# A change to a kernel

A Trainium2 kernel in raw Bass. Each change is traced through the code before it is run; then its result is given, and at the end why.

## The inputs

The reference program's inputs, by name, type and shape:

~~~text
x: float32 [32, 64, 256]
ctx_1024: float32 [32, 1601, 256]
mask_BxSxS2_ik1: int32 [32, 64, 1601]
L0_xattn_Wq: float32 [256, 256]
L0_xattn_bq: float32 [256]
L0_xattn_Wk: float32 [256, 256]
L0_xattn_bk: float32 [256]
L0_xattn_Wv: float32 [256, 256]
L0_xattn_bv: float32 [256]
L0_attn_Wq: float32 [256, 256]
L0_attn_bq: float32 [256]
L0_attn_Wk: float32 [256, 256]
L0_attn_bk: float32 [256]
L0_attn_Wv: float32 [256, 256]
L0_attn_bv: float32 [256]
L0_attn_Wo: float32 [256, 256]
L0_attn_bo: float32 [256]
L0_attn_dp_w1: float32 [256, 128]
L0_attn_dp_b1: float32 [128]
L0_attn_ln_g: float32 [128]
L0_attn_ln_b: float32 [128]
L0_attn_dp_w2: float32 [128, 1]
L0_attn_dp_b2: float32 [1]
L0_attn_g_w1: float32 [1, 16]
L0_attn_g_b1: float32 [16]
L0_attn_g_w2: float32 [16, 1]
L0_attn_g_b2: float32 [1]
L0_ffn_wqkv: float32 [24, 256]
L0_ffn_w1: float32 [8, 1408, 256]
L0_ffn_w2: float32 [8, 256, 704]
~~~

## The kernel

This version passes the check below. Parts that the changes do not touch are left out, as marked.

~~~python
from contextlib import ExitStack
import numpy as np
import concourse.bass as bass
from concourse import mybir
F32 = mybir.dt.float32
BF16 = mybir.dt.bfloat16
F16 = mybir.dt.float16
I32 = mybir.dt.int32
U32 = mybir.dt.uint32
ALU = mybir.AluOpType
ACT = mybir.ActivationFunctionType
AX = mybir.AxisListType
P = 128
B, S, D = 32, 64, 256
NK = 1601
H, DH = 16, 16
E, F, TOP = 8, 704, 2
DC = D // P
TOK = B * S
TILES = TOK // P
KT = -(-NK // P)
# ... lines 22 to 25 left out
OUT = [2 * PW * p for p in range(PAIRS)]
WHOLE = PAIRS - 1
LIFT = 6.0
VW = DH + 1
# ... lines 30 to 41 left out
CH = 512
NCH = TOK // CH
NEWTON = 15
UH = H // 2
CT = CH // P
AUGR = 64 + 3 * H
KPROJ = DC * KC
STRIP = 2 * DH
STACK = 3 * STRIP
ST = 256
NT = (TOP * TOK + E * (ST - 1)) // ST
NH = NT * ST // P
NR = TOP * TILES * E
UN = FT // 2
# ... lines 56 to 62 stand in the diff
VU = -(-KT // 2)
MUNITS = 2 * PAIRS
# ... lines 65 to 78 left out
    for at, (kind, n, banks) in enumerate(uses):
# ... lines 80 to 94 left out
def program(nc, a, out):
    with ExitStack() as ctx:
        def sb(name, shape, dt=F32):
            return ctx.enter_context(nc.sbuf_tensor(name, shape, dt))
        def sem(name):
            return ctx.enter_context(nc.semaphore(name))
        score = ctx.enter_context(nc.psum_tensor("score", [P, 4, 512], F32))
# ... lines 102 to 122 left out
            def step(ins):
                ins.then_inc(s_newton, 1)
                chain[0] = chain[0] + 1
                dve.wait_ge(s_newton, chain[0])
# ... lines 127 to 135 left out
        with ExitStack() as c1:
# ... lines 137 to 217 left out
            def strip(r, c):
                at = STRIP * ((r + c % 2) % 4)
                return slice(at, at + STRIP)
            with nc.Block() as block:
                @block.sync
                def _(sp):
                    sp.dma_start(x_all[:], a["x"].rearrange("(t p) d -> p t d", p=P)).then_inc(x_in, 16)
                    for dst, src in CONSTS:
                        sp.dma_start(dst, src).then_inc(consts_in, 16)
# ... lines 227 to 236 left out
                    def stack_queries(b, j):
                        sp.wait_ge(qb_ready, 2 * b + 2)
                        for r in range(4):
                            for z, src in enumerate((qh, ql, qh)):
                                sp.dma_start(qst[STRIP * z:STRIP * z + STRIP, j].rearrange("p (t r) q -> p t r q", t=DC)[:, :, r],
                                             src[STRIP * r:STRIP * r + STRIP, j].rearrange("p t a q -> p t (a q)")).then_inc(qst_in[j], 16)
# ... lines 243 to 247 left out
                    def stack_keys(b, part):
                        sp.wait_ge(k_kept, KPROJ * b + (KPROJ // 2 if part == 0 else KPROJ))
                        after(sp, st_done, KT * b + (KSPLIT + 1 - KT if part == 0 else 0))
                        for r in range(4):
                            for z, src in enumerate((kh, kh, kl)):
                                for c in (2 * part, 2 * part + 1):
                                    cols = slice(KW * c, min(KW * c + KW, NK))
                                    sp.dma_start(kst[STRIP * z:STRIP * z + STRIP].rearrange("p (t r) k -> p t r k", t=DC)[:, :, r, cols],
                                                 src[strip(r, c), :, cols]).then_inc(stacked[part], 16)
# ... lines 257 to 272 left out
                def _(pool):
                    def add(i):
# ... lines 275 to 316 left out
                def _(dve):
# ... lines 318 to 351 left out
                    def keep_vh(b, j, u):
                        n = KROWS[2 * u]
                        tiles = min(2, KT - 2 * u)
# ... lines 355 to 358 left out
                    def keep_vl(b, j, u):
                        n = KROWS[2 * u]
                        tiles = min(2, KT - 2 * u)
# ... lines 362 to 370 left out
                    def normalize(b, i, j):
                        dve.wait_ge(pv_done, b * KT + KT)
                        if j == 0:
                            after(dve, att_done, i)
                        rows = slice(S * j, S * j + S)
                        for jj in range(2):
                            q = slice(S * jj, S * jj + S)
                            two = o_acc[q, 0:OUT[WHOLE]].rearrange("q (p z w) -> q p z w", z=2, w=PW)
                            one = o_acc[q, OUT[WHOLE]:OUT[WHOLE] + PW]
                            head = slice(DH * jj, DH * jj + DH)
                            dve.tensor_copy(ohigh[q, 0:WHOLE], two[:, :, 0, head]).then_inc(rs_done, 1)
                            dve.tensor_copy(osum[rows, WHOLE, jj], one[:, head]).then_inc(osum_done, 1)
                            dve.reciprocal(rs[rows, 0:WHOLE, jj], two[:, :, 0, 2 * DH]).then_inc(osum_done, 1)
                            dve.reciprocal(rs[rows, WHOLE:PAIRS, jj], one[:, 2 * DH:PW]).then_inc(osum_done, 1)
                        dve.wait_ge(rs_done, b * 2 + 2)
                        for jj in range(2):
                            q = slice(S * jj, S * jj + S)
                            two = o_acc[q, 0:OUT[WHOLE]].rearrange("q (p z w) -> q p z w", z=2, w=PW)
                            dve.tensor_tensor(osum[rows, 0:WHOLE, jj], ohigh[q, 0:WHOLE], two[:, :, 1, DH * jj:DH * jj + DH], ALU.add).then_inc(osum_done, 1)
                    def maxima(b, j, n):
# ... lines 391 to 393 left out
                        dve.tensor_tensor_reduce(junk[:, n % 2], ring[:, 0:2, 0:KW],
                                                 mbias[:, 2 * KW * half:2 * KW * half + 2 * KW].rearrange("p (c k) -> p c k", c=2),
                                                 1.0, -3e38, ALU.add, ALU.max, mx[:, p, half:half + 1]).then_inc(m_read, 1)
                    def shift(b):
                        dve.wait_ge(m_read, b * MUNITS + MUNITS)
                        after(dve, mt_done, b)
                        dve.tensor_reduce(m8[:], mx[:], AX.X, ALU.max).then_inc(m8_done, 1)
                    def spread_shift(b):
                        dve.wait_ge(mt_done, b + 1)
                        rows = slice(64, 64 + PAIRS)
                        dve.scalar_tensor_tensor(qaug[rows], mt_ps.unsqueeze(1).to_broadcast([PAIRS, PAIRS, P]), MOST,
                                                 sel_m[rows].unsqueeze(2).to_broadcast([PAIRS, PAIRS, P]),
                                                 ALU.min, ALU.mult).then_inc(qaug_ready, 1)
                    def prepare_mask(b, i, j):
# ... lines 408 to 410 left out
                        dve.tensor_scalar(mbias[:, 0:NK], msk[:], 1, -BIG, ALU.is_equal, ALU.mult).then_inc(mask_ready, 1)
# ... lines 412 to 430 left out
                    dve.wait_ge(q_kept, DC * NCH)
# ... lines 432 to 435 left out
                def _(act):
# ... lines 437 to 451 left out
                    for n in range(NCH):
                        for t in range(n * (CH // P), (n + 1) * (CH // P)):
                            at = P * t - CH * n
# ... lines 455 to 485 left out
                def _(pe):
# ... lines 487 to 566 left out
                    def values(b, j, kt):
# ... lines 568 to 572 left out
                        for p in range(PAIRS):
                            high, low = ph[0:n, u, p, :], pl[0:n, u, p, :]
                            at, vv, last = OUT[p], v[0:n, j, kt, p], kt == KT - 1
# ... lines 576 to 587 left out
                    def period(b, i, j, do_a, do_b):
                        nb, ni, nj = b + 1, i + j, 1 - j
                        for kind, n in PE_ORDER:
# ... lines 591 to 594 left out
                            elif kind == "K" and do_b:
                                project_k(nb, nj, n)
                            elif kind == "M" and do_b:
                                max_scores(nb, ni, nj, n)
                            elif kind == "V" and do_b:
                                project_v(nb, nj, n)
                            elif kind == "T" and do_b:
# ... lines 602 to 605 left out
                    pe.wait_ge(q_kept, DC * NCH)
                    periods(pe, period)
        with ExitStack() as c2:
            def sb2(name, shape, dt=F32):
# ... lines 610 to 615 stand in the diff
                wq2, wk2, wo2 = (sb3(n, [P, DC, D]) for n in ("wq2", "wk2", "wo2"))
                wvd = sb3("wvd", [P, DC, D + DP])
# ... lines 618 to 644 left out
                CONSTS2 = [(wq2[:], a["aWq"]), (wk2[:], a["aWk"]), (bq2[:], a["abq"]), (bk2[:], a["abk"])]
                CONSTS3 = [(wvd[:, :, 0:D], a["aWv"]), (wvd[:, :, D:D + DP], a["dp_w1"])]
# ... lines 647 to 653 stand in the diff
                N_CONSTS2, N_CONSTS3 = 16 * len(CONSTS2), 16 * len(CONSTS3)
                consts2_in, consts3_in = sem("consts2_in"), sem("consts3_in")
# ... lines 656 to 671 left out
                bo_added, ao_turned, aoT_ready, wo_done, x3_ready = (
                    sem(n) for n in ("bo_added", "ao_turned", "aoT_ready", "wo_done", "x3_ready"))
                r_done, mixed_kept = sem("router_done"), sem("mixed_kept")
# ... lines 675 to 681 stand in the diff
                    return [t - lag] if 0 <= t - lag < TILES else []
                def late(t, lag):
# ... lines 684 to 690 stand in the diff
                with nc.Block() as block:
                    @block.sync
                    def _(sp):
                        for dst, src in CONSTS2:
                            sp.dma_start(dst, src).then_inc(consts2_in, 16)
                        for dst, src in CONSTS3:
                            sp.dma_start(dst, src).then_inc(consts3_in, 16)
# ... lines 698 to 717 left out
                        for n in range(NCH):
                            part = slice(CH * n, CH * n + CH)
                            sp.wait_ge(x3_ready, CT * n + CT)
# ... lines 721 to 726 left out
                    def _(pool):
                        def low_weights(n):
                            k = n % PIECES
                            pool.wait_ge(ws_high, n + 1)
                            pool.tensor_tensor(w_parts[k][:, 1], w_whole[k][:], w_parts[k][:, 0], ALU.subtract).then_inc(ws_low, 1)
                        def queries(t):
                            pool.wait_ge(q2_kept, DC * (t // CT) + DC)
                            after(pool, st2_done, 2 * (t - 1))
                            for z in range(2):
                                pool.tensor_tensor(qb[:, t % 2, z], q2[:, z, :, P * t:P * t + P].unsqueeze(2).to_broadcast([P, DC, 2, P]),
                                                   sel_p[:].unsqueeze(1).unsqueeze(3).to_broadcast([P, DC, 2, P]), ALU.mult).then_inc(qb_ready, 1)
# ... lines 738 to 741 left out
                        pool.tensor_tensor(x_all[:], x_all[:], bo2[:].unsqueeze(1).to_broadcast([P, TILES, D]), ALU.add).then_inc(bo_added, 1)
# ... lines 743 to 753 left out
                    def _(dve):
# ... lines 755 to 763 left out
                        def stats(t, z):
                            dve.bn_stats(ln_st[:, t, :], x_all[:, t, :]).then_inc(st3[z], 1)
# ... lines 766 to 771 left out
                        def normalize(t, z):
                            dve.tensor_scalar(ao[:, t, :], x_all[:, t, :], ln_mv[:, t, 0:1], ln_y[:, t:t + 1],
                                              ALU.subtract, ALU.mult).then_inc(xn3[z], 1)
                        count = [0]
                        def step(ins):
                            ins.then_inc(d_step, 1)
                            count[0] += 1
                            dve.wait_ge(d_step, count[0])
                        def over_tiles(w, n):
                            return w[:].unsqueeze(1).to_broadcast([P, CT, n])
                        def gate_moments(n):
                            first, end = CT * n, CT * n + CT
                            dve.wait_ge(vd_kept, end)
                            for t in range(first, end):
                                dve.bn_stats(ln_st[:, t, :], hd[:, t]).then_inc(hd_st, 1)
                            dve.wait_ge(hd_st, end)
                            for t in range(first, end):
                                dve.bn_aggr(ln_mv[:, t, :], ln_st[:, t, :]).then_inc(hd_mv, 1)
                            dve.wait_ge(hd_mv, end)
                            newton(first, CT)
                        def gate_hidden(n):
                            first, end = CT * n, CT * n + CT
                            for t in range(first, end):
                                dve.tensor_scalar(hd[:, t], hd[:, t], ln_mv[:, t, 0:1], ln_y[:, t:t + 1],
                                                  ALU.subtract, ALU.mult).then_inc(hd_norm, 1)
                            dve.wait_ge(hd_norm, end)
                            h = hd[:, first:end]
                            step(dve.tensor_tensor(h, h, over_tiles(lng, DP), ALU.mult))
                            dve.tensor_tensor(h, h, over_tiles(lnb, DP), ALU.add).then_inc(hd_ready, 1)
                        def gate_drift(n):
                            dve.wait_ge(hd_gelu, n + 1)
                            step(dve.tensor_tensor(hg[:], hg[:], over_tiles(w2d, DP), ALU.mult))
                            step(dve.tensor_reduce(drift[:, 0], hg[:], AX.X, ALU.add))
                            step(dve.tensor_scalar(drift[:, 1], drift[:, 0], b2d[:, 0:1], None, ALU.add))
                            step(dve.tensor_tensor(pre[:, 0], over_tiles(gw1, GW), drift[:, 1].unsqueeze(2).to_broadcast([P, CT, GW]), ALU.mult))
                            dve.tensor_tensor(pre[:, 0], pre[:, 0], over_tiles(gb1, GW), ALU.add).then_inc(pre_ready, 1)
                        def gate_sum(n):
                            dve.wait_ge(pre_gelu, n + 1)
                            step(dve.tensor_tensor(gin[:], pre[:, 1], over_tiles(gw2, GW), ALU.mult))
                            dve.tensor_reduce(gate[:, 0], gin[:], AX.X, ALU.add).then_inc(gin_ready, 1)
                        def gate_values(n):
                            dve.wait_ge(gate_ready, n + 1)
                            dve.wait_ge(clear_done, 4)
                            after(dve, pv2_done, CT * (n - 1))
                            for b in range(2):
                                rows = slice(64 * b, 64 * b + 64)
                                dve.tensor_tensor(v2[rows, n % 2, :, :, b, 0:DH], vb[rows, CT * n:CT * n + CT].rearrange("p t (h d) -> p t h d", h=H),
                                                  gate[rows, 1].unsqueeze(2).unsqueeze(3).to_broadcast([S, CT, H, DH]), ALU.mult).then_inc(v2_ready, 1)
# ... lines 820 to 830 left out
                        for n in range(NCH):
                            for m in range(DC):
                                cols = slice(CH * n, CH * n + CH)
                                for z, (high, kept, dst, bias) in enumerate(((q2h_kept, q2_kept, q2, bq2), (k2h_kept, k2_kept, k2, bk2))):
                                    dve.wait_ge(high, n * DC + m + 1)
                                    dve.scalar_tensor_tensor(dst[:, 1, m, cols], q_bank(z, m), bias[:, m:m + 1], dst[:, 0, m, cols],
                                                             ALU.add, ALU.subtract).then_inc(kept, 1)
# ... lines 838 to 842 left out
                            for t in range(CT * n, CT * n + CT):
                                dve.wait_ge(vd_done, t + 1)
                                dve.tensor_tensor(vb[:, t], out2[t % 2][:, 0:D], bv2[:], ALU.add)
                                dve.tensor_tensor(hd[:, t], out2[t % 2][:, D:D + DP], b1d[:], ALU.add).then_inc(vd_kept, 1)
# ... lines 847 to 850 left out
                        def maxima(t):
                            dve.wait_ge(s2_done, 2 * t + 2)
                            dve.tensor_reduce(m16[:], score[:, 0:2].rearrange("p r (h k) -> p (r h) k", k=S), AX.X, ALU.max).then_inc(m16_done, 1)
                        def spread(t):
# ... lines 855 to 857 left out
                            dve.tensor_tensor(aug2[64:AUGR, t % 2], score[64:AUGR, 0, 0:S].unsqueeze(1).to_broadcast([rows, H, S]),
                                              sel16[64:AUGR].unsqueeze(2).to_broadcast([rows, H, S]), ALU.mult).then_inc(aug2_ready, 1)
                        def outputs(t):
                            dve.wait_ge(pv2_done, t + 1)
                            o = ring[0:S, 0:2, 0:UH * 2 * VW].rearrange("q g (h b w) -> q g h b w", h=UH, b=2)
                            dve.reciprocal(rs2[:], o[:, :, :, :, DH]).then_inc(rs2_done, 1)
                            dve.wait_ge(rs2_done, t + 1)
                            for b in range(2):
                                dve.tensor_tensor(ao[64 * b:64 * b + 64, t, :].rearrange("q (g h d) -> q g h d", g=2, h=UH), o[:, :, :, b, 0:DH],
                                                  rs2[:, :, :, b].unsqueeze(3).to_broadcast([S, 2, UH, DH]), ALU.mult).then_inc(ao_ready, 1)
                        def add_out(t):
                            if t == 0:
                                dve.wait_ge(bo_added, 1)
                            dve.wait_ge(wo_done, t + 1)
                            dve.tensor_tensor(x_all[:, t, :], x_all[:, t, :], o_acc[:, D:2 * D], ALU.add).then_inc(x3_ready, 1)
# ... lines 873 to 911 stand in the diff
                            act.wait_ge(turned[z], t + 1 + (z and 1 - t % 2))
                            src = proj[:, D * (t % 2):D * (t % 2) + D] if z else score[:, t % 2, 0:D]
                            act.activation(qt_all[:, :, P * t:P * t + P], src.rearrange("p (c k) -> p c k", c=DC), ACT.Copy).then_inc(xnT_ready[z], 1)
# ... lines 915 to 923 left out
                        for n in range(NCH):
                            for m in range(DC):
                                for z, (done, kept, dst, bias) in enumerate(((q2_done, q2h_kept, q2, bq2), (k2_done, k2h_kept, k2, bk2))):
                                    act.wait_ge(done, n * DC + m + 1)
                                    act.activation(dst[:, 0, m, CH * n:CH * n + CH], q_bank(z, m), ACT.Identity, bias=bias[:, m:m + 1]).then_inc(kept, 1)
                            if n + 1 < NCH:
                                for t in range(CT * (n + 1), CT * (n + 2)):
                                    keep_turned(t, 0)
                            for k in range(EARLY_W // NCH):
                                high_weights(EARLY_W // NCH * n + k)
# ... lines 934 to 941 left out
                            act.activation(gate[:, 1], gate[:, 0], ACT.Tanh, bias=gb2[:, 0:1]).then_inc(gate_ready, 1)
# ... lines 943 to 948 stand in the diff
                                act.wait_ge(st2_done, 2 * u + 2)
                                after(act, pv2_done, u - 1)
                                act.activation(pT2[:, u % 2], score[:, 2:4].rearrange("p r (h q) -> p (r h) q", q=S), ACT.Exp, scale=0.25).then_inc(exp2_done, 1)
                            for u in tiles(t, 2):
# ... lines 953 to 960 stand in the diff
                                elif at == 3:
                                    gelu_drift(n + 1)
# ... lines 963 to 968 stand in the diff
                            pe.wait_ge(xn3[0], t + 1)
# ... lines 970 to 976 left out
                        for n in range(NCH):
                            pe.wait_ge(xnT_ready[0], CT * (n + 1))
                            for m in range(DC):
                                for z, (w, done, kept) in enumerate(((wq2, q2_done, q2_kept), (wk2, k2_done, k2_kept))):
# ... lines 981 to 984 left out
                                    mm.then_inc(done, 1)
# ... lines 986 to 996 left out
                        def strips(high):
                            for c in range(DC):
                                for bank in range(2):
                                    at = STRIP * (2 * high + bank)
# ... lines 1001 to 1041 left out
                        def values2(t):
# ... lines 1043 to 1045 left out
                            for h in range(H):
                                at = 2 * VW * (h % UH)
# ... lines 1048 to 1051 left out
                        def turn_out(t):
                            pe.wait_ge(ao_ready, 2 * t + 2)
                            after(pe, x3_ready, t)
                            for c in range(DC):
                                mm = pe.transpose(o_acc[:, P * c:P * c + P], ao[:, t, P * c:P * c + P], ident[:])
                            mm.then_inc(ao_turned, 1)
                        def project_out(t):
                            pe.wait_ge(aoT_ready, t + 1)
                            for c in range(DC):
                                mm = pe.matmul(o_acc[:, D:2 * D], aoT[:, t % 2, c, :], wo2[:, c, :], start=(c == 0), stop=(c == DC - 1), skip_group_check=True)
                            mm.then_inc(wo_done, 1)
# ... lines 1063 to 1068 left out
                        def route(t):
                            pe.wait_ge(xnT_ready[1], t + 1)
                            after(pe, mixed_kept, t - t % 2)
                            at = 3 * E * (t % 2)
                            for c in range(DC):
                                mm = pe.matmul(score[:, 1, at:at + 3 * E], qt_all[:, c, P * t:P * t + P], wr[:, c, :],
                                               start=(c == 0), stop=(c == DC - 1), skip_group_check=True)
                            mm.then_inc(r_done, 1)
# ... lines 1077 to 1099 stand in the diff
            upper = c2.enter_context(nc.sbuf_tensor("upper", [P, P], BF16))
            ones16 = c2.enter_context(nc.sbuf_tensor("ones16", [P, P], BF16))
# ... lines 1102 to 1115 stand in the diff
            t88 = c2.enter_context(nc.sbuf_tensor("t88", [P, E, E], F32))
            rank = c2.enter_context(nc.sbuf_tensor("rank", [P, TOP * TILES, E], F32))
            slot = c2.enter_context(nc.sbuf_tensor("slot", [P, 3, TOP * TILES], F32))
            sloti = c2.enter_context(nc.sbuf_tensor("sloti", [P, 3, TOP * TILES], I32))
# ... lines 1120 to 1122 left out
            sval = c2.enter_context(nc.sbuf_tensor("sval", [P, TOP, TILES], F32))
            vals = c2.enter_context(nc.sbuf_tensor("vals", [P, 3, TOP * TILES], F16))
            hot_hi = c2.enter_context(nc.sbuf_tensor("hot_hi", [P, TOP * TILES, NH], F16))
            hot_lo = c2.enter_context(nc.sbuf_tensor("hot_lo", [P, TOP * TILES, P], F16))
            hot_v = c2.enter_context(nc.sbuf_tensor("hot_v", [P, TOP * TILES, 3, NH], F16))
            away = c2.enter_context(nc.sbuf_tensor("away", [P, NH], F32))
            from_row = c2.enter_context(nc.sbuf_tensor("from_row", [P, NH], U32))
            to_row = c2.enter_context(nc.sbuf_tensor("to_row", [P, NH], U32))
# ... lines 1131 to 1137 left out
            hep = c2.enter_context(nc.sbuf_tensor("hep", [P, 2, 2, FT, ST], F16))
            ys = c2.enter_context(nc.sbuf_tensor("ys", [P, 2, 2, D], F32))
# ... lines 1140 to 1149 stand in the diff
            ag_done, sil_done, he_done, heh_ready, hel_ready, y_done, y_kept, sc_done = (
                sem(n) for n in ("ag_done", "sil_done", "he_done", "heh_ready", "hel_ready", "y_done", "y_kept", "rows_added"))
            out_done = sem("out_done")
# ... lines 1153 to 1159 stand in the diff
                                     (vals[:, 0], a["ids"])):
                        sp.dma_start(dst, src).then_inc(iota_in, 16)
# ... lines 1162 to 1175 left out
                    sp.wait_ge(te_ready, 1)
# ... lines 1177 to 1183 left out
                def _(pool):
# ... lines 1185 to 1190 left out
                    def scatter(i):
                        pool.wait_ge(y_kept, 2 * i + 2)
                        after(pool, sc_done, 32 * i)
                        for half in range(2):
                            h = 2 * i + half
                            pool.indirect_dma_start(acc_d, bass.IndirectOffsetOnAxis(ap=to_row[:, h:h + 1], axis=0),
                                                    ys[:, i % 2, half, :], None, compute_op=ALU.add).then_inc(sc_done, 16)
                    pool.wait_ge(rows_ready, 1)
                    pool.wait_ge(xn_stored, 16 * NCH)
                    for i in range(2):
                        gather(i)
                    pool.wait_ge(acc_stored, 16 * (NCH + 1))
# ... lines 1203 to 1209 left out
                def _(dve):
                    dve.memset(he[:], 0.0).then_inc(he_clear, 1)
                    count = [0]
                    def step(ins):
# ... lines 1214 to 1245 stand in the diff
                        step(dve.scalar_tensor_tensor(sval[:, 1], sc2[:, :, 1], VSCALE, sc2[:, :, 3], ALU.mult, ALU.mult))
                        flat = sval[:].rearrange("p k t -> p (k t)")
                        step(dve.tensor_copy(vals[:, 1], flat))
                        step(dve.tensor_tensor(vals[:, 2], flat, vals[:, 1], ALU.subtract))
                    def place():
                        dve.wait_ge(rank_done, 1)
                        step(dve.tensor_scalar(cnt[:, 0], proj[:, NR:NR + E], float(ST - 1), None, ALU.add))
                        step(dve.tensor_scalar(cnt[:, 1], cnt[:, 0], ST.bit_length() - 1, None, ALU.logical_shift_right))
                        step(dve.tensor_scalar(tcount[:, 0], cnt[:, 1], 1.0, None, ALU.max))
                        step(dve.tensor_tensor(t88[:], tri8[:], tcount[:, 0].unsqueeze(1).to_broadcast([P, E, E]), ALU.mult))
                        step(dve.tensor_reduce(tcount[:, 1], t88[:], AX.X, ALU.add))
                        step(dve.tensor_scalar(tcount[:, 2], tcount[:, 1], float(ST), None, ALU.mult))
                        hot = pick[:].rearrange("p k t e -> p (k t) e")
                        step(dve.tensor_tensor(rank[:], proj[:, 0:NR].rearrange("p (n e) -> p n e", e=E),
                                               tcount[:, 2].unsqueeze(1).to_broadcast([P, TOP * TILES, E]), ALU.add))
# ... lines 1261 to 1268 left out
                        for n in range(HOT):
# ... lines 1270 to 1273 left out
                            dve.tensor_tensor(hot_v[:, part], hot_hi[:, part].unsqueeze(2).to_broadcast([P, size, 3, NH]),
                                              vals[:, :, part].rearrange("p v n -> p n v").unsqueeze(3).to_broadcast([P, size, 3, NH]),
                                              ALU.mult).then_inc(hot_ready, 1)
# ... lines 1277 to 1279 left out
                        dve.tensor_scalar(tei[:], tef[:], -1.0, None, ALU.add).then_inc(te_ready, 1)
                        dve.wait_ge(inv_done, 1)
# ... lines 1282 to 1286 left out
                        dve.tensor_tensor(wslot[:], s_ps[:, 0, 2 * NH:3 * NH], wslot[:], ALU.add).then_inc(rows_ready, 1)
                    def low_product(i, u):
# ... lines 1289 to 1292 left out
                        dve.tensor_tensor(hep[:, i % 2, 1, 2 * u:2 * u + 2].rearrange("p t q -> p (t q)"), he[:, g % 2],
                                          hep[:, i % 2, 0, 2 * u:2 * u + 2].rearrange("p t q -> p (t q)"), ALU.subtract).then_inc(hel_ready, 1)
                    def low_rows(i):
                        dve.wait_ge(xh_ready, i + 1)
                        dve.tensor_tensor(xp[:, i % 2, 1].rearrange("p c q -> p (c q)"), out2[i % 2][:, :],
                                          xp[:, i % 2, 0].rearrange("p c q -> p (c q)"), ALU.subtract).then_inc(xl_ready, 1)
                    def gates(i, u):
# ... lines 1300 to 1303 left out
                        if u < UN - 1:
                            dve.tensor_tensor(he[:, g % 2], sil[:, g % 2], score[:, b + 1, :], ALU.mult).then_inc(he_done, 1)
                        else:
                            dve.tensor_tensor(he[:, g % 2, 0:ST], sil[:, g % 2, 0:ST], score[:, b + 1, 0:ST], ALU.mult)
                            dve.tensor_tensor(he[0:64, g % 2, ST:2 * ST], sil[0:64, g % 2, ST:2 * ST], score[0:64, b, ST:2 * ST],
                                              ALU.mult).then_inc(he_done, 1)
                    def keep_y(i):
                        dve.wait_ge(y_done, i + 1)
                        after(dve, sc_done, 32 * (i - 1))
                        for half in range(2):
# ... lines 1314 to 1320 stand in the diff
                    for i in range(NT):
                        gates(i, 0)
# ... lines 1323 to 1335 left out
                def _(act):
# ... lines 1337 to 1351 left out
                    def high_product(i, u):
                        g = UN * i + u
                        act.wait_ge(he_done, g + 1)
# ... lines 1355 to 1365 stand in the diff
                    high_rows(0)
# ... lines 1367 to 1373 left out
                def _(pe):
# ... lines 1375 to 1381 left out
                    def up(i, u):
# ... lines 1383 to 1385 left out
                        for bank, part, block in blocks if u < UN - 1 else blocks[0:3]:
                            at = slice(ST * part, ST * part + ST)
                            for c in range(DC):
                                for z, y in PARTS:
                                    mm = pe.matmul(score[:, 2 * (g % 2) + bank, at], w1p[:, i % 2, c, z, P * block:P * block + P], xp[:, i % 2, y, c, :],
                                                   start=(c == 0 and z == y), stop=(c == DC - 1 and z == 1), skip_group_check=True)
                        mm.then_inc(ag_done, 1)
                    def down(i):
# ... lines 1394 to 1396 left out
                        for half in range(2):
                            for p in range(FT):
                                w = FROWS[p]
                                for z, y in PARTS:
# ... lines 1401 to 1407 stand in the diff
                    mm.then_inc(tot_done, 1)
                    pe.matmul(proj[:, 0:NR], upper[:], pick[:].rearrange("p k t e -> p (k t e)"), start=True, stop=False, skip_group_check=True)
                    pe.wait_ge(tot_kept, 1)
                    for n in range(TOP):
                        mm = pe.matmul(proj[:, 0:NR + E], totb[:, n], before[:, n], start=False, stop=(n == TOP - 1), skip_group_check=True)
                    mm.then_inc(rank_done, 1)
                    size = TOP * TILES // HOT
                    for n in range(TOP * TILES):
                        if n % size == 0:
                            pe.wait_ge(hot_ready, n // size + 1)
                        mm = pe.matmul(s_ps[:, 0, 0:3 * NH], hot_lo[:, n], hot_v[:, n].rearrange("p v h -> p (v h)"),
                                       start=(n == 0), stop=(n == TOP * TILES - 1))
                    mm.then_inc(inv_done, 1)
                    turn_rows(0)
                    pe.wait_ge(rows_ready, 1)
# ... lines 1423 to 1454 left out
    before = np.concatenate([earlier, run[:, None] % E == np.arange(E)], 1).reshape(TOP, P, NR + E).transpose(1, 0, 2)
# ... lines 1456 to 1490 left out
~~~

## The check

Each version is built for the chip and then run in the instruction-level simulator with its race detector on. The run must end, and the outputs must be finite and agree with the reference within bounds. A version can fail by a data race, a semaphore race, a deadlock, NaN or inf, wrong values, a read of memory that it has not written, or a refusal by the build. The simulator fills memory that was never written with NaN and refuses most reads of bytes that still belong to an earlier tile. The race detector takes semaphore waits and drains, with what follows from them, as order. Queue order serves between TensorE's matmuls and transposes, except in the row-tile case below; on another engine it does not order a compute instruction's write after an earlier compute instruction's read, whatever the distance. It also counts as data races, when nothing orders them, two engines on one PSUM bank and 32-partition quadrant, reads included; two matmuls from different row tiles of one tiling mode into one bank and quadrant; and two Pool instructions in which different Q7 cores both read or both write the same 16 partitions, the cores being counted from each operand's start partition. A wait on an engine's compute instruction covers its earlier compute instructions. Most reads of SBUF or PSUM bytes last written under another tensor's name are refused, padding included.

## Change 1, to the kernel above

~~~diff
--- before.py
+++ after.py
@@ -56,7 +56,7 @@
 VSCALE = 1024.0
 WP = 2 * F
 HOT = 4
-N_IOTA = 16 * 10
+N_IOTA = 16 * 9
 KW = -(-NK // (4 * DC)) * DC
 NKP = KC * KW
 KUNITS = [(c + 2 * half, t) for half in range(2) for t in range(DC) for c in range(2)]
@@ -610,6 +610,17 @@
                 return c2.enter_context(nc.sbuf_tensor(name, shape, dt))
             wr = sb2("wr", [P, DC, 3 * E])
             mixed = sb2("mixed", [P, TILES, 3 * E])
+            iota8 = sb2("iota8", [P, E], F32)
+            lg = sb2("lg", [P, TILES, E], F32)
+            pr = sb2("pr", [P, TILES, E, E], F32)
+            red = sb2("red", [P, 2, TILES, E], F32)
+            top = sb2("top", [P, TILES, 8], F32)
+            tix = sb2("tix", [P, TILES, 8], U32)
+            tif = sb2("tif", [P, TILES, TOP], F32)
+            sc2 = sb2("sc2", [P, TILES, 4], F32)
+            pick = sb2("pick", [P, TOP, TILES, E], BF16)
+            soft_in, soft_out, sc_in, sc_out, pick_ready = (
+                sem(n) for n in ("soft_in", "soft_out", "sc_in", "sc_out", "pick_ready"))
             with ExitStack() as c3:
                 def sb3(name, shape, dt=F32):
                     return c3.enter_context(nc.sbuf_tensor(name, shape, dt))
@@ -647,7 +658,7 @@
                 CONSTS3 += [(t[:], a[n].partition_broadcast(P)) for t, n in ((bv2, "abv"), (b1d, "dp_b1"), (bo2, "abo"))]
                 CONSTS3 += [(sel_p[:], a["sel_p"]), (same_q[:], a["same_q"]), (causal[:], a["causal"]), (kcst[:], a["kcst"]),
                             (sel16[64:AUGR], a["sel16"]), (aug2[0:S, 0], a["delta16"]), (aug2[0:S, 1], a["delta16"]),
-                            (wo2[:], a["aWo"]), (wr[:], a["wqkvT"])]
+                            (wo2[:], a["aWo"]), (wr[:], a["wqkvT"]), (iota8[:], a["iota8"].partition_broadcast(P))]
                 CONSTS3 += [(t[:], a[n].partition_broadcast(P)) for t, n in (
                     (lng, "ln_g"), (lnb, "ln_b"), (w2d, "dp_w2"),
                     (gw1, "g_w1"), (gb1, "g_b1"), (gw2, "g_w2"), (b2d, "dp_b2"), (gb2, "g_b2"))]
@@ -675,7 +686,7 @@
                 out2 = (proj, o_acc)
                 N_W = E * PIECES
                 EARLY_W = 8
-                LAST = TILES + 7
+                LAST = TILES + 6
                 def q_bank(z, m):
                     return ring[:, z] if m == 0 else score[:, 2 + z]
                 def tiles(t, lag):
@@ -684,7 +695,7 @@
                     n, half = divmod(t - lag - CT, CT)
                     return [CT * n + 2 * half, CT * n + 2 * half + 1] if 0 <= n < NCH and half < 2 else []
                 def routed(t):
-                    done = [u for v in range(t) for u in late(v, 5)]
+                    done = [u for v in range(t) for u in late(v, 4)]
                     return len(done)
                 def shifts():
                     return range(-1, LAST)
@@ -873,39 +884,73 @@
                         def keep_mixed(t):
                             dve.wait_ge(r_done, t + 2)
                             dve.tensor_copy(mixed[:, t:t + 2].rearrange("p t e -> p (t e)"), score[:, 1, 0:2 * 3 * E]).then_inc(mixed_kept, 2)
+                        q3, k3, v3 = (mixed[:, :, E * n:E * n + E] for n in range(3))
+                        def chunk_tiles(n):
+                            return slice(CT * n, CT * n + CT)
+                        def mix(n):
+                            at = chunk_tiles(n)
+                            dve.wait_ge(mixed_kept, CT * n + CT)
+                            step(dve.tensor_tensor(pr[:, at], q3[:, at].unsqueeze(3).to_broadcast([P, CT, E, E]),
+                                                   k3[:, at].unsqueeze(2).to_broadcast([P, CT, E, E]), ALU.mult))
+                            step(dve.tensor_reduce(red[:, 0, at], pr[:, at], AX.X, ALU.max))
+                            dve.tensor_tensor(pr[:, at], pr[:, at], red[:, 0, at].unsqueeze(3).to_broadcast([P, CT, E, E]),
+                                              ALU.subtract).then_inc(soft_in, 1)
+                        def choose(n):
+                            at = chunk_tiles(n)
+                            dve.wait_ge(soft_out, n + 1)
+                            step(dve.tensor_reduce(red[:, 0, at], pr[:, at], AX.X, ALU.add))
+                            step(dve.reciprocal(red[:, 1, at], red[:, 0, at]))
+                            step(dve.tensor_tensor(pr[:, at], pr[:, at], v3[:, at].unsqueeze(2).to_broadcast([P, CT, E, E]), ALU.mult))
+                            step(dve.tensor_reduce(red[:, 0, at], pr[:, at], AX.X, ALU.add))
+                            step(dve.tensor_tensor(lg[:, at], red[:, 0, at], red[:, 1, at], ALU.mult))
+                            for t in range(CT * n, CT * n + CT):
+                                op = dve.max(top[:, t, :], lg[:, t, :])
+                            step(op)
+                            dve.tensor_tensor(sc2[:, at, 0], top[:, at, 1], top[:, at, 0], ALU.subtract).then_inc(sc_in, 1)
+                            for t in range(CT * n, CT * n + CT):
+                                op = dve.max_index(tix[:, t, :], top[:, t, :], lg[:, t, :])
+                            step(op)
+                            step(dve.tensor_copy(tif[:, at], tix[:, at, 0:TOP]))
+                            for k in range(TOP):
+                                dve.tensor_tensor(pick[:, k, at], iota8[:].unsqueeze(1).to_broadcast([P, CT, E]),
+                                                  tif[:, at, k].unsqueeze(2).to_broadcast([P, CT, E]), ALU.is_equal).then_inc(pick_ready, 1)
                         for t in shifts():
                             n, at = divmod(t, CT)
+                            for u in tiles(t, 3):
+                                add_out(u)
                             for u in tiles(t, -1):
                                 maxima(u)
+                            for u in tiles(t, 3):
+                                dve.wait_ge(x3_ready, u + 1)
+                                stats(u, 1)
                             if t == -1:
                                 gate_sum(0)
+                            if at == 0 and n < NCH:
+                                gate_values(n)
+                            if at == 2 and 0 <= n < NCH - 1:
+                                gate_drift(n + 1)
+                            if at == 3 and 0 < n <= NCH:
+                                for u in range(CT * (n - 1), CT * n):
+                                    normalize(u, 1)
                             for u in tiles(t, -1):
                                 spread(u)
-                            for u in late(t, 5)[0:1]:
+                            for u in late(t, 4)[0:1]:
                                 keep_mixed(u)
-                            if at == 0 and n < NCH:
-                                gate_values(n)
                             for u in tiles(t, 1):
                                 outputs(u)
-                            for u in tiles(t, 3):
-                                add_out(u)
-                                dve.wait_ge(x3_ready, u + 1)
-                                stats(u, 1)
-                            if 0 <= n < NCH - 1:
-                                if at == 0:
-                                    gate_moments(n + 1)
-                                elif at == 1:
-                                    gate_hidden(n + 1)
-                                elif at == 2:
-                                    gate_drift(n + 1)
-                                else:
-                                    gate_sum(n + 1)
-                            if at == CT - 1 and 0 < n <= NCH:
+                            if at == 0 and 0 <= n < NCH - 1:
+                                gate_moments(n + 1)
+                            if at == 1 and 0 <= n < NCH - 1:
+                                gate_hidden(n + 1)
+                            if at == 1 and n >= 2:
+                                mix(n - 2)
+                            if at == 2 and 0 < n <= NCH:
                                 moments(1, CT * (n - 1), CT * n)
-                                normalize(CT * (n - 1), 1)
-                                normalize(CT * (n - 1) + 1, 1)
-                                normalize(CT * (n - 1) + 2, 1)
-                                normalize(CT * (n - 1) + 3, 1)
+                            if at == 3 and 0 <= n < NCH - 1:
+                                gate_sum(n + 1)
+                            if at == 3 and n >= 2:
+                                choose(n - 2)
+                        choose(NCH - 1)
                     @block.scalar
                     def _(act):
                         def keep_turned(t, z):
@@ -943,6 +988,13 @@
                         gelu_hidden(0)
                         gelu_drift(0)
                         tanh_gate(0)
+                        def soften(n):
+                            act.wait_ge(soft_in, n + 1)
+                            flat = pr[:, CT * n:CT * n + CT].rearrange("p t e j -> p (t e j)")
+                            act.activation(flat, flat, ACT.Exp).then_inc(soft_out, 1)
+                        def weigh(n):
+                            act.wait_ge(sc_in, n + 1)
+                            act.activation(sc2[:, CT * n:CT * n + CT, 1], sc2[:, CT * n:CT * n + CT, 0], ACT.Exp).then_inc(sc_out, 1)
                         for t in shifts():
                             n, at = divmod(t, CT)
                             for u in tiles(t, 0):
@@ -953,8 +1005,12 @@
                                 act.wait_ge(ao_turned, u + 1)
                                 after(act, wo_done, u - 1)
                                 act.activation(aoT[:, u % 2], o_acc[:, 0:D].rearrange("p (c k) -> p c k", c=DC), ACT.Copy).then_inc(aoT_ready, 1)
-                            for u in late(t, 4):
+                            for u in late(t, 3):
                                 keep_turned(u, 1)
+                            if at == 2 and n >= 2:
+                                soften(n - 2)
+                            if at == 0 and n >= 3:
+                                weigh(n - 3)
                             if 0 <= n < NCH - 1:
                                 if at == 2:
                                     gelu_hidden(n + 1)
@@ -963,6 +1019,8 @@
                                     tanh_gate(n + 1)
                             for u in tiles(t, 0):
                                 high_weights(EARLY_W + u)
+                        soften(NCH - 1)
+                        weigh(NCH - 1)
                     @block.tensor
                     def _(pe):
                         def turn_x(t):
@@ -1077,23 +1135,22 @@
                         pe.wait_ge(k2_kept, DC * NCH)
                         pe.wait_ge(vd_kept, TILES)
                         for t in shifts():
+                            for u in tiles(t, 3):
+                                project_out(u)
                             for u in tiles(t, 0):
                                 scores2_t(u)
-                            for u in tiles(t, 3):
-                                project_out(u)
                             for u in tiles(t, -1):
                                 scores2(u)
+                            for u in tiles(t, 2):
+                                turn_out(u)
                             for u in tiles(t, 1):
                                 values2(u)
                             for u in tiles(t, -1):
                                 turn_maxima2(u)
-                            for u in late(t, 5):
+                            for u in late(t, 4):
                                 route(u)
-                            for u in tiles(t, 2):
-                                turn_out(u)
-                            for u in late(t, 4):
+                            for u in late(t, 3):
                                 turn_late(u)
-            iota8 = c2.enter_context(nc.sbuf_tensor("iota8", [P, E], F32))
             iota_lo = c2.enter_context(nc.sbuf_tensor("iota_lo", [P, P], F32))
             iota_hi = c2.enter_context(nc.sbuf_tensor("iota_hi", [P, NH], F32))
             iota_t = c2.enter_context(nc.sbuf_tensor("iota_t", [1, NT], F32))
@@ -1102,14 +1159,6 @@
             before = c2.enter_context(nc.sbuf_tensor("before", [P, TOP, NR + E], BF16))
             tri8 = c2.enter_context(nc.sbuf_tensor("tri8", [P, E, E], F32))
             spare = c2.enter_context(nc.sbuf_tensor("spare", [P, NH], F32))
-            lg = c2.enter_context(nc.sbuf_tensor("lg", [P, TILES, E], F32))
-            pr = c2.enter_context(nc.sbuf_tensor("pr", [P, TILES, E, E], F32))
-            red = c2.enter_context(nc.sbuf_tensor("red", [P, 2, TILES, E], F32))
-            top = c2.enter_context(nc.sbuf_tensor("top", [P, TILES, 8], F32))
-            tix = c2.enter_context(nc.sbuf_tensor("tix", [P, TILES, 8], U32))
-            tif = c2.enter_context(nc.sbuf_tensor("tif", [P, TILES, TOP], F32))
-            sc2 = c2.enter_context(nc.sbuf_tensor("sc2", [P, TILES, 4], F32))
-            pick = c2.enter_context(nc.sbuf_tensor("pick", [P, TOP, TILES, E], BF16))
             totb = c2.enter_context(nc.sbuf_tensor("totb", [P, TOP, P], BF16))
             cnt = c2.enter_context(nc.sbuf_tensor("cnt", [P, 2, E], I32))
             tcount = c2.enter_context(nc.sbuf_tensor("tcount", [P, 3, E], F32))
@@ -1140,10 +1189,9 @@
             iota_in = sem("iota_in")
             w1_in, w2_in = ([sem(f"{n}{j}") for j in range(2)] for n in ("w1_in", "w2_in"))
             he_clear = sem("he_clear")
-            rt, soft_in, soft_out, sc_in, sc_out = (
-                sem(n) for n in ("router_step", "soft_in", "soft_out", "sc_in", "sc_out"))
-            pick_ready, tot_done, tot_kept, rank_done, te_ready, hot_ready, inv_done, rows_ready = (
-                sem(n) for n in ("pick_ready", "totals_done", "totals_kept", "rank_done", "tile_expert_ready",
+            rt = sem("router_step")
+            tot_done, tot_kept, rank_done, te_ready, hot_ready, inv_done, rows_ready = (
+                sem(n) for n in ("totals_done", "totals_kept", "rank_done", "tile_expert_ready",
                                  "hot_ready", "slots_inverted", "rows_ready"))
             xg_in, xt_done, xh_ready, xl_ready = ([sem(f"rows_in{j}") for j in range(3)], sem("rows_turned"),
                                                   sem("rows_high_ready"), sem("rows_low_ready"))
@@ -1153,7 +1201,7 @@
             with nc.Block() as block:
                 @block.sync
                 def _(sp):
-                    for dst, src in ((iota8[:], a["iota8"].partition_broadcast(P)), (iota_lo[:], a["iota_lo"].partition_broadcast(P)),
+                    for dst, src in ((iota_lo[:], a["iota_lo"].partition_broadcast(P)),
                                      (iota_hi[:], a["iota_hi"].partition_broadcast(P)), (iota_t[:], a["iota_t"]),
                                      (upper[:], a["upper"]), (ones16[:], a["ones16"]), (before[:], a["before"]),
                                      (tri8[:], a["tri8"].partition_broadcast(P)), (spare[:], a["spare"]),
@@ -1214,32 +1262,8 @@
                         ins.then_inc(rt, 1)
                         count[0] += 1
                         dve.wait_ge(rt, count[0])
-                    q, k, v3 = (mixed[:, :, E * n:E * n + E] for n in range(3))
-                    def route():
-                        step(dve.tensor_tensor(pr[:], q.unsqueeze(3).to_broadcast([P, TILES, E, E]),
-                                               k.unsqueeze(2).to_broadcast([P, TILES, E, E]), ALU.mult))
-                        step(dve.tensor_reduce(red[:, 0], pr[:], AX.X, ALU.max))
-                        dve.tensor_tensor(pr[:], pr[:], red[:, 0].unsqueeze(3).to_broadcast([P, TILES, E, E]), ALU.subtract).then_inc(soft_in, 1)
-                        dve.wait_ge(soft_out, 1)
-                        step(dve.tensor_reduce(red[:, 0], pr[:], AX.X, ALU.add))
-                        step(dve.reciprocal(red[:, 1], red[:, 0]))
-                        step(dve.tensor_tensor(pr[:], pr[:], v3.unsqueeze(2).to_broadcast([P, TILES, E, E]), ALU.mult))
-                        step(dve.tensor_reduce(red[:, 0], pr[:], AX.X, ALU.add))
-                        step(dve.tensor_tensor(lg[:], red[:, 0], red[:, 1], ALU.mult))
-                        for t in range(TILES):
-                            op = dve.max(top[:, t, :], lg[:, t, :])
-                        step(op)
-                        dve.tensor_tensor(sc2[:, :, 0], top[:, :, 1], top[:, :, 0], ALU.subtract).then_inc(sc_in, 1)
-                        for t in range(TILES):
-                            op = dve.max_index(tix[:, t, :], top[:, t, :], lg[:, t, :])
-                        step(op)
-                        step(dve.tensor_copy(tif[:], tix[:, :, 0:TOP]))
-                        dve.wait_ge(iota_in, N_IOTA)
-                        for n in range(TOP):
-                            dve.tensor_tensor(pick[:, n], iota8[:].unsqueeze(1).to_broadcast([P, TILES, E]),
-                                              tif[:, :, n].unsqueeze(2).to_broadcast([P, TILES, E]), ALU.is_equal).then_inc(pick_ready, 1)
                     def weigh_slots():
-                        dve.wait_ge(sc_out, 1)
+                        dve.wait_ge(sc_out, NCH)
                         step(dve.tensor_scalar(sc2[:, :, 2], sc2[:, :, 1], 1.0, None, ALU.add))
                         step(dve.reciprocal(sc2[:, :, 3], sc2[:, :, 2]))
                         dve.tensor_scalar(sval[:, 0], sc2[:, :, 3], VSCALE, None, ALU.mult)
@@ -1314,7 +1338,7 @@
                             h = 2 * i + half
                             dve.tensor_scalar(ys[:, i % 2, half, :], s_ps[:, i % 2, D * half:D * half + D], wslot[:, h:h + 1],
                                               1.0 / (VSCALE * WSCALE * WSCALE), ALU.mult, ALU.mult).then_inc(y_kept, 1)
-                    route()
+                    dve.wait_ge(iota_in, N_IOTA)
                     weigh_slots()
                     place()
                     low_rows(0)
@@ -1355,11 +1379,6 @@
                         if u == 0:
                             after(act, y_done, i - 1)
                         act.activation(hep[:, i % 2, 0, 2 * u:2 * u + 2].rearrange("p t q -> p (t q)"), he[:, g % 2], ACT.Copy).then_inc(heh_ready, 1)
-                    act.wait_ge(soft_in, 1)
-                    flat = pr[:].rearrange("p t e j -> p (t e j)")
-                    act.activation(flat, flat, ACT.Exp).then_inc(soft_out, 1)
-                    act.wait_ge(sc_in, 1)
-                    act.activation(sc2[:, :, 1], sc2[:, :, 0], ACT.Exp).then_inc(sc_out, 1)
                     act.wait_ge(tot_done, 1)
                     act.activation(totb[:].rearrange("p k q -> p (k q)"), o_acc[:, 0:TOP * P], ACT.Copy).then_inc(tot_kept, 1)
                     act.wait_ge(he_clear, 1)
@@ -1401,7 +1420,7 @@
                                     mm = pe.matmul(s_ps[:, i % 2, D * half:D * half + D], hep[0:w, i % 2, z, p, P * half:P * half + P], w2p[0:w, i % 2, y, p, :],
                                                    start=(p == 0 and z == y), stop=(p == FT - 1 and z == 1), skip_group_check=True)
                         mm.then_inc(y_done, 1)
-                    pe.wait_ge(pick_ready, TOP)
+                    pe.wait_ge(pick_ready, TOP * NCH)
                     for n in range(TOP):
                         mm = pe.matmul(o_acc[:, P * n:P * n + P], pick[:, n].rearrange("p t e -> p (t e)"), ones16[:],
                                        start=True, stop=True, skip_group_check=True)
~~~

### Trace

1. The diff in order:
- `N_IOTA` goes from 16\*10 to 16\*9.
- `iota8`, `lg`, `pr`, `red`, `top`, `tix`, `tif`, `sc2`, `pick` and five semaphores move ahead of the `c3` stack.
- `CONSTS3` gains the `iota8` load.
- `LAST` becomes TILES+6, and `routed` uses lag 4.
- The DVE of the attention block gains `mix` and `choose` per chunk, and its shift order changes.
- ACT gains `soften` and `weigh`; `keep_turned(u, 1)` moves to lag 3.
- PE order changes: `project_out` comes first, `route` moves to lag 4, `turn_late` to lag 3.
- The last block drops the `iota8` load, `route()` and two ACT activations. DVE gets a bare `iota_in` wait, `weigh_slots` waits for `sc_out` of NCH, and PE waits for `pick_ready` of TOP\*NCH.

2. Loads. The old list of `iota_in` had ten entries: `iota8`, `iota_lo`, `iota_hi`, `iota_t`, `upper`, `ones16`, `before`, `tri8`, `spare`, `vals`. Nine remain, and 16\*9 = 144 fits. `N_CONSTS3` is taken after the list is complete, so it counts `iota8`. The DVE's wait on `consts3_in` is in left-out lines. One semaphore serves the list, so a wait for its total also covers `iota8`.

3. Space. The growth under `c3` is 32+512+4096+1024+512+512+128+256+512 = 7584 bytes per partition. The total cannot be formed from the printed lines. `sem` enters on the outer `ctx`, so the number of live semaphores at the end is unchanged.

4. Schedule of the late tiles. With TILES 16 and CT 4, `shifts()` is -1..21. `late(t, 3)` gives 0,1 at t=7, 2,3 at t=8, and 14,15 at t=20. `late(t, 4)` gives 0,1 at t=8 and 14,15 at t=21. `normalize(.., 1)` for tiles 0..3 runs at t=7, for 12..15 at t=19. `moments` runs at t=6 and t=18, after `stats` of tiles 3 and 15 in the same shift. All tiles are reached.

5. Does the new order lock? Shift t=11, DVE: `add_out(8)` waits for `project_out(8)`, which PE now issues first and whose `aoT` came from ACT in shift 10. `maxima(12)` waits for `scores2(12)`. `normalize(4..7)` precedes `gate_sum(3)`? The guard `n < NCH - 1` holds at n=2, so `gate_sum(3)` runs. It waits for `pre_gelu`, made by ACT after `keep_turned(4, 1)`, which needs `turn_late(4)`, which needs `normalize` from earlier on the DVE. That chain runs forward. Shift t=6: `gate_drift(2)` waits for `gelu_hidden(2)`. ACT first needs `ao_turned` for tile 4, whose `turn_out` needs `x3_ready` of 4, given by `add_out(3)` at the head of the same DVE shift. This also runs forward.

6. Bank 1 of `score`. `route(0)` at t=8 follows `turn_maxima2(9)` on PE, which uses the maxima already reduced from banks 0 and 1. `keep_mixed(0)` waits `r_done` of 2. `routed` is shifted by the same one as `route`, and `scores2` still precedes `route` in a shift. The line calling `routed` is left out.

7. Router chunks. `mix(0)` at t=9 waits `mixed_kept` of 4, reached by `keep_mixed(0)` at t=8 and `keep_mixed(2)` earlier in t=9. `mix(3)` is at t=21. `soften` runs at t=10, 14, 18 and once after the loop. `choose` runs at t=11, 15, 19 and once after; `weigh` at t=12, 16, 20 and once after. Counts end at `soft_in` 4, `soft_out` 4, `sc_in` 4, `sc_out` 4, `pick_ready` 2\*4 = 8. Every wait value matches.

8. Hazards inside a chunk. The DVE page of the Trainium skill says that a same-engine read after write needs a semaphore. Each dependent pair in `choose` is stepped. The loop of `dve.max` is stepped on its last instruction, which covers the three before. The in-place exponent on `pr` is fenced by `soft_in` and `soft_out`. Chunks touch disjoint tile slices. Shapes [P,4,8,8] and [P,4,8] agree, and the operands are in SBUF.

9. Waits that went with the removed `route()`. The old DVE code had `dve.wait_ge(iota_in, N_IOTA)` directly before the `pick` writes that increment `pick_ready`. PE then did `pe.wait_ge(pick_ready, TOP)` and `pe.matmul(o_acc[...], pick[...], ones16[:], ...)`. So the `pick_ready` wait also ordered PE after the DMA into `ones16`. Does anything replace that?

10. In the new code all eight increments of `pick_ready` happen in the attention block, before `ones16` is even allocated. The load `(ones16[:], a["ones16"])` is issued by SP in the last block and signals only `iota_in`. `pe.wait_ge(pick_ready, TOP * NCH)` is met at block entry. The moved `iota_in` wait sits on the DVE, ahead of `weigh_slots()`, and PE waits for nothing from the DVE before its first matmul. The printed PE body has no `iota_in` wait; seven lines at its head are left out, where `turn_rows` must be defined.

11. First trip: n=0, the moving operand is `ones16[:]`, 128 bf16 columns. SP still has to issue `ones16` as its fifth load, and the DMA page of the Trainium skill gives about 2 µs before a completion counts. The next matmul reads `upper`, also loaded under `iota_in`. After `tot_kept`, whose chain is PE `tot_done` to ACT, `before` is read; that chain never meets `iota_in` either. `rank_done` guards only DVE work. Nothing orders these reads against the DMA writes.

12. Other readers. `iota_lo`, `iota_hi`, `tri8` and `spare` on the DVE are behind its own wait. The second `hot` stage on PE is behind `hot_ready`, hence behind `iota_in`.

13. Weighing. The chunked router and the reordered shifts close. The uncovered PE reads of `ones16`, `upper` and `before` exist on every schedule, unless a left-out line waits. The forecast is a data race between the loads and the first matmul of the last block. The same read could instead be refused as unwritten or stale bytes, which is the second possibility.

Verdict before the run: it fails with a data race (chance of passing: 6 in 100).

### Result

The version read memory that it had not written, or went out of bounds.

~~~text
RuntimeError: Attempt to read data for sbuf tensor ones16 (id: 116) accessed memory that's potentially conflicting with
  - wq2 (line 626, 
~~~

## Trying a fix

Steps 9 to 11 found this: `ones16` (id 116) is read over bytes last written as `wq2`, whose entry carries line 626 before the message is cut. PE needs its own `iota_in` wait before its first matmul; it also covers `upper` and `before`.

~~~diff
--- before.py
+++ after.py
@@ -1421,4 +1421,5 @@
                                                    start=(p == 0 and z == y), stop=(p == FT - 1 and z == 1), skip_group_check=True)
                         mm.then_inc(y_done, 1)
+                    pe.wait_ge(iota_in, N_IOTA)
                     pe.wait_ge(pick_ready, TOP * NCH)
                     for n in range(TOP):
~~~

All nine loads signal `iota_in`, so 144 means that `ones16`, `upper` and `before` have landed. SP issues these loads at the head of its body, ahead of its wait for `te_ready`, so the new wait closes no cycle. It adds no storage and no increment. The remaining risk is a fault in the reordered attention shifts that this error hid, above all around bank 1 of `score`, where the caller of `routed` is left out; a pass remains likely. Chance of passing: 86 in 100.

The patched version passed the check.

The run confirms that the wait on PE removes the refused read and that the reordered shifts close in the simulator; the patched version was not run on a chip. The patch cures the fault. It also makes PE wait for loads that its first matmul does not read, such as `tri8` and `spare`. A separate semaphore for `ones16`, `upper` and `before` would be another place to mend; no run tested that.

## Why change 1 failed

The rule that decides the case is the check's own: most reads of bytes last written under another tensor's name are refused, and the matmul's read of `ones16` is one of them. A transfer's data has landed only at the full semaphore count. Before the change, `route()` waited for `iota_in` ahead of the `pick` writes, and that kept PE behind the loads. A chip could be harmed too: nothing printed holds PE back, so it could sum with old bytes and give wrong ranks.

The trace in hindsight. Steps 9 to 11 found the lost wait and the unloaded `ones16`. Step 13 then ranked the outcomes wrongly: "The forecast is a data race between the loads and the first matmul", with the refused read second. It did not check which of the two would be reported first. Step 11 also says that the matmul after the first trip reads `upper`. With `TOP` of 2 the second trip reads `ones16` again, and `upper` is read only after it; this does not change the fault.

The printed code favoured the refusal. PE's `pick_ready` wait is met from the start of the block, and `ones16` stands fifth in SP's list. The matmul thus likely comes before any byte of `ones16` is written. The tensor is allocated only after `c3` closes, so its space can hold bytes under another name.

The patched version passed with that one wait added, so the error hid no second fault that the check can find, and the closing of the router chunks and shifts in steps 4 to 7 agrees with the run.

To carry over. When a block that waited for a load is moved earlier, list every engine that was ordered behind that load only through the block's semaphore, and check that each is still ordered behind it, by its own wait or by another chain of waits. If the reader runs before any byte of the load is written in reused space, a refused stale read is likely, ahead of a race report.
